# A change to a kernel

A Trainium2 kernel in raw Bass. Each change is traced through the code before it is run; then its result is given, and at the end why.

## The inputs

The reference program's inputs, by name, type and shape:

~~~text
x: float32 [1250, 512]
src: int32 [20000]
dst: int32 [20000]
L0_gnn_fc_w: float32 [512, 512]
L0_gnn_fc_b: float32 [512]
L0_gnn_w1_1: float32 [512, 512]
L0_gnn_w2_1: float32 [512, 512]
L0_gnn_b_1: float32 [512]
L0_gnn_w1_2: float32 [512, 512]
L0_gnn_w2_2: float32 [512, 512]
L0_gnn_b_2: float32 [512]
L0_ffn_W_f: float32 [1024, 512]
L0_ffn_b_f: float32 [512]
L0_ffn_W_i: float32 [1024, 512]
L0_ffn_b_i: float32 [512]
L0_ffn_W_c: float32 [1024, 512]
L0_ffn_b_c: float32 [512]
L0_ffn_W_o: float32 [1024, 512]
L0_ffn_b_o: float32 [512]
~~~

## The kernel

This version passes the check below. Parts that the changes do not touch are left out, as marked.

~~~python
from contextlib import ExitStack
import math
import concourse.bass as bass
from concourse import mybir
F32 = mybir.dt.float32
BF16 = mybir.dt.bfloat16
I32 = mybir.dt.int32
I16 = mybir.dt.int16
ALU = mybir.AluOpType
ACT = mybir.ActivationFunctionType
AX = mybir.AxisListType
P = 128
BANKS = 8
BANK = 512
ALPHA = 0.1
LAMBDA = 1.0
EPS = 1e-5
def gnn_lstm_kernel(nc, x, src, dst, fc_w, fc_b, w1_1, w2_1, b_1, w1_2, w2_2, b_2,
                    W_f, b_f, W_i, b_i, W_c, b_c, W_o, b_o, out):
    N, D = x.shape
    E = src.shape[0]
    K = D // P
    R = 125
    T = N // R
    EP = E // (2 * R)
    G = 4 * K
    NBLK = [(a, min(BANK, N - a)) for a in range(0, N, BANK)]
    B = len(NBLK)
    PER = BANK // R
    CB = -(-T // PER)
    DEG_AT = (T - PER * (CB - 1)) * R
    HOT = T * R + P - R + 3
    assert T * R == N and EP * 2 * R == E and T % 2 == 0 and EP <= P and 2 * CB < BANKS
    with ExitStack() as ctx:
        def sb(name, shape, dt=F32):
            return ctx.enter_context(nc.sbuf_tensor(name, shape, dt))
        def sem(name):
# ... lines 38 to 50 stand in the diff
        W_END = W_AT + 3 * HALF
        END = max(W_END, NORM_AT + N)
        arena_at = -(-nc.sbuf_base // 32) * 32
        arena = sb("arena", [P, END])
        def region(at, n, parts=P):
# ... lines 56 to 75 stand in the diff
        edge_c = early(4 * EP, R).rearrange("p (s h e) -> p s h e", s=2, h=2)
        iota = early(HOT // 2, R).bitcast(I16)
        hot_src = [early(HOT // 2, R).bitcast(BF16) for h in range(4)]
        hot_dst = [early((R + 1) // 2, R).bitcast(BF16)[:, 0:R] for h in range(4)]
        block_counts = [early(N, R) for h in range(2)]
        zeros = early(BANK // 2, R).bitcast(BF16)
# ... lines 82 to 93 left out
        zT = region(ROWS_AT, G * N).rearrange("p (g n) -> p g n", g=G)
        wx = region(WX_AT, G * D).rearrange("p (k g d) -> p k g d", k=K, g=4)
        xT = region(XT_AT, K * N).rearrange("p (k n) -> p k n", k=K)
        w_part = [region(W_AT + n * HALF, HALF).bitcast(BF16).rearrange("p (k g d) -> p k g d", k=K, g=4)
                  for n in range(3)]
        SLOTS = 3
        split = [region(SPLIT_AT + n * D, D) for n in range(SLOTS)]
        WIN = 418
        WINS = [(a, min(WIN, N - a) if a == 0 else 416) for a in (0, 418, 834)]
        assert sum(w for _, w in WINS) == N
# ... lines 104 to 114 left out
        hT = region(W_AT + HALF, K * N).rearrange("p (k n) -> p k n", k=K)
# ... lines 116 to 120 left out
        ident = sb("ident", [P, P])
# ... lines 122 to 125 left out
        most = sb("most", [1, 1])
        many_flag = sb("many_flag", [1, 1], I32)
        norm_c = sb("norm_c", [P, T])
        bias_r = sb("bias_r", [3 * K + G, P])
        bias = sb("bias", [P, 3 * K + G])
        stats = sb("stats", [P, T, 6])
        mv = sb("mv", [P, T, 2])
        rstd = sb("rstd", [P, T])
# ... lines 134 to 144 left out
        ps = ctx.enter_context(nc.psum_tensor("ps", [P, BANKS, BANK], F32))
# ... lines 146 to 149 left out
        wx_in = sem("wx_in")
# ... lines 151 to 163 left out
        squares_ready = sem("squares_ready")
        scale_ready = sem("scale_ready")
# ... lines 166 to 172 stand in the diff
        part3_ready = sem("part3_ready")
        hot_used = sem("hot_used")
        counted = sem("counted")
        block_out = sem("block_out")
        filled = [sem(f"filled{b}") for b in range(BANKS)]
        emptied = [sem(f"emptied{b}") for b in range(BANKS)]
        chained = sem("chained")
        stat_ready = sem("stat_ready")
        var_ready = sem("var_ready")
        std_ready = sem("std_ready")
        root_ready = sem("root_ready")
        norm_ready = sem("norm_ready")
# ... lines 185 to 193 left out
        ln_rows = sem("ln_rows")
        state_out = sem("state_out")
        rest_taken = sem("rest_taken")
        piece_in = [sem(f"piece_in{n}") for n in range(SLOTS)]
        high_ready = sem("high_ready")
        rest_ready = sem("rest_ready")
        mid_ready = sem("mid_ready")
        low_ready = sem("low_ready")
# ... lines 202 to 211 left out
        oper_ready = sem("oper_ready")
        diff_step = sem("diff_step")
# ... lines 214 to 242 stand in the diff
            def __init__(self, source, parts, keep, taken, to):
                self.source = source
                self.parts = parts
                self.keep = keep
                self.taken = taken
                self.to = to
        A, D_, E_ = 0, 2, 3
        def all_sweeps(eng, sweep, before=None):
            before = before or {}
            sweep(0, Sweep(None, (), False, (), 0))
            with eng.Fori(0, 2) as r:
                sweep(r * 2 + 1, Sweep(0, (0,), False, (), 1))
# ... lines 255 to 266 left out
        def _(sp):
            for s, e in ((0, src), (1, dst)):
                sp.dma_start(edge_i[s], e.rearrange("(p t) -> p t", p=EP)).then_inc(edges_in, 16)
            sp.dma_start(xr, x.rearrange("(t p) d -> p t d", p=R)).then_inc(x_in, 16)
            at = 0
            for b in (fc_b, b_1, b_2, b_f, b_i, b_o, b_c):
                sp.dma_start(bias_r[at:at + K, :], b.rearrange("(k p) -> k p", p=P)).then_inc(bias_in, 16)
# ... lines 274 to 293 stand in the diff
            with sp.If(sp.value_load(flag[0:1, 0:1], min_val=0, max_val=1) != 0):
                sp.dma_start(region(ROWS_AT, G * N), zx_kept).then_inc(zx_back, 16)
                for g, w in enumerate((W_f, W_i, W_o, W_c)):
                    sp.dma_start(wh[:, :, g, :], w[D:2 * D, :].rearrange("(k p) d -> p k d", p=P)).then_inc(wh_in, 16)
            out_v = out.rearrange("(t p) d -> p t d", p=R)
            for t in range(T):
                wait_emptied(sp, "out", t)
                sp.dma_start(out_v[:, t, :], xr[:, t, :]).then_inc(stored, 16)
            sp.wait_ge(stored, 16 * T)
        @block.gpsimd
        def _(pool):
            nc.gpsimd.memset(ident[:, :], 0.0).then_inc(consts, 1)
# ... lines 306 to 322 left out
            nc.gpsimd.tensor_scalar(rstd[0:R, :], sums[0:R, 1, :], 1.0 / D, EPS, ALU.mult, ALU.add)\
                .then_inc(var_ready, 1)
            for half in range(2):
                nc.gpsimd.memset(block_counts[half], 0.0).then_inc(counts_split, 1)
            with pool.Fori(0, T // 2) as np_:
                for half in range(2):
                    n = np_ * 2 + half
# ... lines 330 to 337 stand in the diff
                nc.gpsimd.tensor_tensor(row_part[2][:, n % T, :], left[n % 2], row_part[1][:, n % T, :],
                                        ALU.subtract).then_inc(part3_ready, 1)
            def sweep(s, sw):
                for i in range(U + 1):
                    if i < U:
                        g = gate[i % LIVE][:, :, 0:WINS[i // K][1]]
                        pool.wait_ge(unit_gated, s * (2 * U) + (2 * i + 2))
                        nc.gpsimd.tensor_tensor(g[:, 1, :], g[:, 1, :], g[:, 3, :], ALU.mult).then_inc(ig_ready, 1)
                    if i >= 1:
# ... lines 347 to 350 left out
                        if sw.to is None:
# ... lines 352 to 354 left out
                            nc.gpsimd.tensor_tensor(g[:, 2, :], hT[:, j, a:a + w], oper[A][:, j, 1 + a:1 + a + w],
                                                    ALU.subtract).then_inc(hidden_ready, 1)
# ... lines 357 to 365 left out
        def _(pe):
            pe.wait_ge(consts, 8)
            pe.wait_ge(edges_f, 2)
            for s in range(2):
                for h in range(2):
                    mm = nc.tensor.transpose(ps[0:R, BANKS - 1, (2 * s + h) * EP:(2 * s + h + 1) * EP],
                                             edge_f[s][:, h * R:(h + 1) * R], ident[0:EP, 0:EP])
            mm.then_inc(edges_turned, 1)
            pe.wait_ge(zeros_ready, 1)
            pe.wait_ge(spans_ready, 1)
            with pe.Fori(0, T // 2) as np_:
                for half in range(2):
# ... lines 378 to 386 left out
                    with pe.Fori(0, count) as i:
                        for k in range(4):
# ... lines 389 to 391 left out
                            for m in range(T):
                                mm = nc.tensor.matmul(ps[:, CB * half + m // PER, m % PER * R:(m % PER + 1) * R],
                                                      hot_src[k][:, m * R:m * R + P], hot_dst[k],
                                                      start=False, stop=False, skip_group_check=True)
                            mm.then_inc(hot_used, 1)
                    nc.tensor.matmul(ps[:, CB * half, 0:1], zeros[:, 0:P], zeros[:, 0:1],
# ... lines 398 to 400 left out
            fill(nc.tensor.transpose(bank("bias", 0)[:, 0:3 * K + G], bias_r[:, :], ident[0:3 * K + G, 0:3 * K + G]),
                 "bias", 0)
            pe.wait_ge(w_in, 16 * 5)
            for o in range(K):
                for i in range(K):
# ... lines 406 to 437 stand in the diff
                    for i in range(K * B):
                        f, (a, w) = i // B, NBLK[i % B]
                        wait_bank(pe, stage, i)
                        for s in range(T):
                            for m in range(6):
                                mm = nc.tensor.matmul(bank(stage, i)[:, 0:w],
                                                      row_part[m // 2][:, s, f * P:(f + 1) * P],
                                                      adj[m % 2][:, s, a:a + w], start=(s == 0 and m == 0),
                                                      stop=(s == T - 1 and m == 5))
                        fill(mm, stage, i)
                with pe.Else():
                    for f in range(K):
                        for n in range(B):
                            wait_bank(pe, stage, f * B + n)
                        for s in range(T):
                            pe.wait_ge(part3_ready, n_before + s + 1)
                            for m in range(3):
                                for n, (a, w) in enumerate(NBLK):
                                    mm = nc.tensor.matmul(bank(stage, f * B + n)[:, 0:w],
                                                          row_part[m][:, s, f * P:(f + 1) * P],
                                                          adj[0][:, s, a:a + w], start=(s == 0 and m == 0),
# ... lines 459 to 505 stand in the diff
                    j = i % K
                    if j == 0:
                        pe.wait_ge(oper_ready, s * U + (i + K - U))
                    pe.wait_ge(z_added, s * U + (i + 1 - U))
                    for q in range(4):
                        for n, part in enumerate(sw.parts):
                            for k in range(K):
                                mm = nc.tensor.matmul(ps[:, 4 * (j % 2) + q, 0:w],
                                                      w_part[part][:, k, q, j * P:(j + 1) * P],
                                                      oper[sw.source][:, k, a:a + w], start=(n + k == 0),
                                                      stop=(n == len(sw.parts) - 1 and k == K - 1))
# ... lines 517 to 524 stand in the diff
            pe.wait_ge(flag_ready, 1)
            with pe.If(pe.value_load(flag[0:1, 0:1], min_val=0, max_val=1) != 0):
                pe.wait_ge(wh_in, 16 * 4)
                with pe.Fori(0, N) as t:
                    pe.wait_ge(h_ready, t + 2)
                    for g in range(G):
                        for k in range(K):
                            mm = nc.tensor.matmul(ps[:, 0, g:g + 1], wh[:, k, g // K, (g % K) * P:(g % K + 1) * P],
# ... lines 533 to 561 stand in the diff
                    .then_inc(sums_ready, 1)
            act.wait_ge(means_ready, 1)
            act.wait_ge(sums_ready, T)
# ... lines 565 to 571 stand in the diff
                    act.wait_ge(counted, n + 1)
                    act.wait_ge(counts_split, n + 1)
                    for b in range(CB):
# ... lines 575 to 580 stand in the diff
            for t in range(T):
                nc.scalar.activation(rows[:, t, :], xr[:, t, :], ACT.Identity, bias=minus_mean[0:R, t:t + 1],
                                     scale=rstd[0:R, t:t + 1]).then_inc(ln_rows, 1)
# ... lines 584 to 614 stand in the diff
                nc.scalar.activation(g[:, 3, :], g[:, 2, :], ACT.Square, accum_out=change[:, 0, l:l + 1])
                nc.scalar.activation(g[:, 1, :], g[:, 0, :], ACT.Square, accum_out=change[:, 1, l:l + 1])\
                    .then_inc(oper_ready, 1)
            def sweep(s, sw):
                for i in range(U + 1):
                    if i < U:
                        a, w = WINS[i // K]
                        g = gate[i % LIVE][:, :, 0:w]
                        if sw.parts:
                            act.wait_ge(z_added, s * U + (i + 3 - U))
                        elif i >= LIVE:
                            act.wait_ge(oper_ready, i - LIVE + 1)
                        if sw.keep:
                            act.wait_ge(oper_ready, s * U + (i - LIVE + 1))
                        z = g if sw.parts and not sw.keep else z4[:, :, i % K, a:a + w]
                        nc.scalar.activation(g[:, 0:3, :], z[:, 0:3, :], ACT.Sigmoid).then_inc(unit_gated, 1)
                        nc.scalar.activation(g[:, 3, :], z[:, 3, :], ACT.Tanh).then_inc(unit_gated, 1)
                    if i >= 1:
                        w = WINS[(i - 1) // K][1]
# ... lines 634 to 636 left out
                    if i >= 2 and sw.to is None:
                        squared(i - 2)
# ... lines 639 to 646 stand in the diff
                with act.Fori(0, N) as t:
                    act.wait_ge(z_ready, t + 1)
                    nc.scalar.activation(gates[:, 0:3 * K], z_now[:, 0:3 * K], ACT.Sigmoid).then_inc(act_ready, 1)
                    nc.scalar.activation(gates[:, 3 * K:G], z_now[:, 3 * K:G], ACT.Tanh).then_inc(act_ready, 1)
# ... lines 651 to 653 left out
        def _(dve):
            link_n = [0]
            def link(ins):
# ... lines 657 to 673 stand in the diff
                for t in range(T):
                    n = n_before + t
                    dve.wait_ge(part1_ready, n + 1)
                    if n >= 2:
                        dve.wait_ge(part3_ready, n - 1)
                    empty(nc.vector.scalar_tensor_tensor(out=left[t % 2], in0=bank(stage, t)[0:R, :],
                                                         scalar=norm_c[0:R, t:t + 1], in1=row_part[0][:, t, :],
                                                         op0=ALU.mult, op1=ALU.subtract), stage, t)
            def sums_out(stage):
                for f in range(K):
                    for n, (a, w) in enumerate(NBLK):
                        wait_filled(dve, stage, f * B + n)
# ... lines 686 to 706 left out
            nc.vector.tensor_copy(edge_c.rearrange("p s h e -> p (s h e)"),
                                  ps[0:R, BANKS - 1, 0:4 * EP]).then_inc(edges_ready, 1)
# ... lines 709 to 738 left out
            dve.wait_ge(std_ready, 1)
            nc.vector.reciprocal(rstd[0:R, :], rstd[0:R, :]).then_inc(scale_ready, 1)
# ... lines 741 to 745 left out
            wait_filled(dve, "bias", 0)
            empty(nc.vector.tensor_copy(bias[:, :], bank("bias", 0)[:, 0:3 * K + G]), "bias", 0)
            for o in range(K):
                wait_filled(dve, "fct", o)
# ... lines 750 to 752 left out
            nc.vector.reciprocal(norm_b, norm_b).then_inc(norm_ready, 1)
            dve.wait_ge(counts_split, T + 2)
            for t in range(T):
                wait_filled(dve, "xT", t)
                empty(nc.vector.tensor_copy(colA[:, :, t * R:(t + 1) * R],
                                            bank("xT", t)[:, 0:K * R].rearrange("p (k r) -> p k r", k=K)), "xT", t)
            wait_filled(dve, "norm", 0)
            ins = nc.vector.tensor_copy(norm_c[0:R, :], bank("norm", 0)[0:R, 0:T])
            empty(ins, "norm", 0)
            wait_emptied(dve, "norm", 0)
            dve.wait_ge(w_in, 16 * 5)
            n = 0
            for layer, pair in ((1, (w11, w21)), (2, (w12, w22))):
                beta = math.log(LAMBDA / layer + 1.0)
                for w, c in zip(pair, (1.0, ALPHA)):
# ... lines 768 to 770 left out
                    for k in range(K):
                        d = w[:, k, k * P:(k + 1) * P]
                        nc.vector.scalar_tensor_tensor(out=d, in0=ident[:, :], scalar=c * (1.0 - beta), in1=d,
                                                       op0=ALU.mult, op1=ALU.add).then_inc(folded, 1)
# ... lines 775 to 815 stand in the diff
            for n in range(2):
                nc.vector.memset(change[:, n, :], 0.0).then_inc(z_added, 1)
            diffs = [0]
            def sweep(s, sw):
                for i in range(U + 2):
                    if i < U and sw.parts:
                        a, w = WINS[i // K]
                        half = 4 * (i % K % 2)
                        z = z4[:, :, i % K, a:a + w]
                        dve.wait_ge(oper_ready, s * U + (i - LIVE + 1))
                        dve.wait_ge(unit_summed, s * U + (i + 1 - U))
                        nc.vector.tensor_tensor(z if sw.keep else gate[i % LIVE][:, :, 0:w], z,
                                                ps[:, half:half + 4, 0:w], ALU.add).then_inc(z_added, 1)
                    if 1 <= i <= U:
                        l = i - 1
                        w, j = WINS[l // K][1], l % K
                        g = gate[l % LIVE][:, :, 0:w]
                        last = WINS[l // K - 1][1]
# ... lines 834 to 837 left out
                        nc.vector.tensor_tensor_scan(cells[:, j, 0:w], g[:, 0, :], g[:, 1, :],
                                                     0.0 if l < K else cells[:, j, last - 1:last],
                                                     ALU.mult, ALU.add).then_inc(cells_ready, 1)
                    if i >= 2 and sw.taken:
# ... lines 842 to 855 left out
                        for n, o in enumerate(sw.taken):
# ... lines 857 to 861 left out
                            ins.then_inc(oper_ready if final else diff_step, 1)
# ... lines 863 to 877 left out
            nc.vector.tensor_reduce(far[:, :], ps[0:1, 0, 0:P], AX.X, ALU.max).then_inc(diff_step, 1)
# ... lines 879 to 882 left out
            with dve.If(dve.value_load(flag[0:1, 0:1], min_val=0, max_val=1) != 0):
# ... lines 884 to 887 left out
                with dve.Fori(0, N) as t:
                    dve.wait_ge(gates_ready, t + 1)
                    z_t = zT[:, :, bass.ds(t, 1)].rearrange("p g o -> p (g o)")
                    nc.vector.tensor_tensor(z_now[:, :], z_t, ps[:, 0, 0:G], ALU.add).then_inc(z_ready, 1)
# ... lines 892 to 921 left out
~~~

## The check

Each version is built for the chip and then run in the instruction-level simulator with its race detector on. The run must end, and the outputs must be finite and agree with the reference within bounds. A version can fail by a data race, a semaphore race, a deadlock, NaN or inf, wrong values, a read of memory that it has not written, or a refusal by the build. The simulator fills memory that was never written with NaN and refuses most reads of bytes that still belong to an earlier tile.

## Change 1, to the kernel above

~~~diff
--- before.py
+++ after.py
@@ -38,13 +38,15 @@
             return ctx.enter_context(nc.semaphore(name))
         X_AT = 0
         ROWS_AT = X_AT + T * D
-        GW_AT = ROWS_AT + T * D
-        GNN_W_AT = GW_AT + 2 * K * D
+        LEFT_AT = ROWS_AT + 3 * T * D // 2
+        GNN_W_AT = LEFT_AT + 2 * D
         A_AT = GNN_W_AT + 4 * K * D
-        COL_AT = A_AT + T * N
-        NORM_AT = COL_AT + 3 * K * N
         SPLIT_AT = ROWS_AT + G * N
         WX_AT = SPLIT_AT + 3 * D
+        COL_AT = max(A_AT + T * N, WX_AT + G * D)
+        NORM_AT = COL_AT + 3 * K * N
+        FCW_AT = NORM_AT - K * D
+        FCT_AT = FCW_AT - K * D
         XT_AT = WX_AT + G * D
         W_AT = XT_AT + K * N
         HALF = K * G * P // 2
@@ -56,20 +58,20 @@
             return arena[0:parts, at:at + n]
         xr = region(X_AT, T * D, R).rearrange("p (t d) -> p t d", t=T)
         rows = region(ROWS_AT, T * D, R).rearrange("p (t d) -> p t d", t=T)
-        fcw, fct = [region(GW_AT + n * K * D, K * D).rearrange("p (k d) -> p k d", k=K) for n in range(2)]
+        fcw, fct = [region(a, K * D).rearrange("p (k d) -> p k d", k=K) for a in (FCW_AT, FCT_AT)]
         w11, w21, w12, w22 = [region(GNN_W_AT + n * K * D, K * D).rearrange("p (k d) -> p k d", k=K)
                               for n in range(4)]
         adj = [region(A_AT + n * T * N // 2, T * N // 2, R).bitcast(BF16).rearrange("p (t n) -> p t n", t=T)
                for n in range(2)]
         row_part = [region(ROWS_AT + n * T * D // 2, T * D // 2, R).bitcast(BF16)
                     .rearrange("p (t d) -> p t d", t=T) for n in range(3)]
-        left = [region(ROWS_AT + 3 * T * D // 2 + n * D, D, R) for n in range(2)]
+        left = [region(LEFT_AT + n * D, D, R) for n in range(2)]
         colA, h0T, aggT = [region(COL_AT + n * K * N, K * N).rearrange("p (k n) -> p k n", k=K)
                            for n in range(3)]
         at = [COL_AT]
         def early(n, parts):
             at[0] += n
-            assert at[0] <= NORM_AT
+            assert at[0] <= FCT_AT
             return region(at[0] - n, n, parts)
         edge_i = [early(2 * R, EP).bitcast(I32) for s in range(2)]
         edge_f = [early(2 * R, EP) for s in range(2)]
@@ -166,7 +168,6 @@
         degrees_ready = sem("degrees_ready")
         most_ready = sem("most_ready")
         many_ready = sem("many_ready")
-        counts_high = sem("counts_high")
         counts_split = sem("counts_split")
         part1_ready = sem("part1_ready")
         part2_ready = sem("part2_ready")
@@ -214,29 +215,45 @@
         worst_ready = sem("worst_ready")
         worst_turned = sem("worst_turned")
         flag_ready = sem("flag_ready")
-        counts = {"bias": 1, "fct": K, "xT": T, "norm": 1, "h0": K * B, "most": 1, "h0r": T,
-                  "agg1": K * B, "res1": K * B, "res1r": T, "agg2": K * B, "res2": K * B,
-                  "res2r": T, "x2T": T, "z": G * B, "out": T}
-        first, at = {}, 0
-        for name, c in counts.items():
-            first[name] = at
-            at += c
+        def turned(stage, rows_):
+            first_, second = (NBLK[0][1] // R, NBLK[1][0] + NBLK[1][1]) if B > 1 else (T, N)
+            second = second // R
+            last = K * (B - 1)
+            return ([(stage, i) for i in range(last)] + [(rows_, t) for t in range(first_)]
+                    + [(stage, i) for i in range(last, last + K // 2)] + [(rows_, t) for t in range(first_, second)]
+                    + [(stage, i) for i in range(last + K // 2, K * B)] + [(rows_, t) for t in range(second, T)])
+        def all_of(stage, n):
+            return [(stage, i) for i in range(n)]
+        GROUPS = [range(0, NBLK[0][1] // R), range(NBLK[0][1] // R, (NBLK[1][0] + NBLK[1][1]) // R),
+                  range((NBLK[1][0] + NBLK[1][1]) // R, T)]
+        X_LATE = 2
+        order = (all_of("bias", 1) + all_of("fct", K) + all_of("xT", T) + all_of("norm", 1)
+                 + turned("h0", "h0r") + all_of("most", 1) + all_of("agg1", K * B) + turned("res1", "res1r")
+                 + all_of("agg2", K * B) + turned("res2", "res2r")
+                 + [("x2T", t) for g in GROUPS[:2] for t in g] + all_of("z", X_LATE)
+                 + [("x2T", t) for t in GROUPS[2]] + all_of("z", G * B)[X_LATE:] + all_of("out", T))
+        number = {product: n for n, product in enumerate(order)}
+        assert len(number) == len(order)
         def bank(stage, i):
-            return ps[:, (first[stage] + i) % BANKS, :]
+            return ps[:, number[stage, i] % BANKS, :]
         def wait_filled(eng, stage, i):
-            n = first[stage] + i
+            n = number[stage, i]
             eng.wait_ge(filled[n % BANKS], n // BANKS + 1)
         def wait_emptied(eng, stage, i):
-            n = first[stage] + i
+            n = number[stage, i]
             eng.wait_ge(emptied[n % BANKS], n // BANKS + 1)
+        def wait_first(eng, stage, n):
+            for i in range(n):
+                if all(number[stage, j] % BANKS != number[stage, i] % BANKS for j in range(i + 1, n)):
+                    wait_emptied(eng, stage, i)
         def wait_bank(eng, stage, i):
-            n = first[stage] + i
+            n = number[stage, i]
             if n >= BANKS:
                 eng.wait_ge(emptied[n % BANKS], n // BANKS)
         def fill(ins, stage, i):
-            ins.then_inc(filled[(first[stage] + i) % BANKS], 1)
+            ins.then_inc(filled[number[stage, i] % BANKS], 1)
         def empty(ins, stage, i):
-            ins.then_inc(emptied[(first[stage] + i) % BANKS], 1)
+            ins.then_inc(emptied[number[stage, i] % BANKS], 1)
         REST_LIMIT = 2.0 ** -5
         CHANGE_LIMIT = 2.0 ** -15
         class Sweep:
@@ -274,20 +291,17 @@
                 at += K
             for to, w in ((fcw, fc_w), (w11, w1_1), (w21, w2_1), (w12, w1_2), (w22, w2_2)):
                 sp.dma_start(to, w.rearrange("(k p) d -> p k d", p=P)).then_inc(w_in, 16)
-            for i in range(K * B - BANKS, K * B):
-                wait_emptied(sp, "agg2", i)
+            wait_first(sp, "agg2", K * B)
             for g, w in enumerate((W_f, W_i, W_o, W_c)):
                 sp.dma_start(wx[:, :, g, :], w[0:D, :].rearrange("(k p) d -> p k d", p=P)).then_inc(wx_in, 16)
-            for i in range(K * B - BANKS, K * B):
-                wait_emptied(sp, "res2", i)
+            wait_first(sp, "res2", K * B)
             for n in range(K * 4):
                 k, g = n // 4, n % 4
                 if n >= SLOTS:
                     sp.wait_ge(low_ready, n - SLOTS + 1)
                 sp.dma_start(split[n % SLOTS], (W_f, W_i, W_o, W_c)[g][D + k * P:D + (k + 1) * P, :])\
                     .then_inc(piece_in[n % SLOTS], 16)
-            for i in range(G * B - BANKS, G * B):
-                wait_emptied(sp, "z", i)
+            wait_first(sp, "z", G * B)
             sp.dma_start(zx_kept, region(ROWS_AT, G * N)).then_inc(zx_saved, 16)
             sp.wait_ge(zx_saved, 16)
             sp.wait_ge(flag_ready, 1)
@@ -330,8 +344,6 @@
                     pool.wait_ge(block_out, n + 3)
                     block_ = block_counts[half].rearrange("p (m d) -> p m d", m=T)
                     high, low = [a[:, :, bass.ds(n * R, R)] for a in adj]
-                    nc.gpsimd.tensor_copy(high, block_).then_inc(counts_high, 1)
-                    pool.wait_ge(counts_high, n + 1)
                     nc.gpsimd.tensor_tensor(low, block_, high, ALU.subtract).then_inc(counts_split, 1)
             for n in range(2 * T):
                 pool.wait_ge(part2_ready, n + 1)
@@ -406,32 +418,38 @@
                     mm = nc.tensor.transpose(bank("fct", o)[:, i * P:(i + 1) * P], fcw[:, o, i * P:(i + 1) * P],
                                              ident[:, :])
                 fill(mm, "fct", o)
-            def to_columns(stage):
-                for t in range(T):
-                    wait_bank(pe, stage, t)
-                    for k in range(K):
-                        mm = nc.tensor.transpose(bank(stage, t)[:, k * R:(k + 1) * R],
-                                                 rows[:, t, k * P:(k + 1) * P], ident[0:R, 0:R])
-                    fill(mm, stage, t)
-            def to_rows(stage, cols, ready):
-                for i in ready:
-                    wait_emptied(pe, *i)
-                for t in range(T):
-                    wait_bank(pe, stage, t)
-                    for k in range(K):
-                        mm = nc.tensor.transpose(bank(stage, t)[0:R, k * P:(k + 1) * P],
-                                                 cols[:, k, t * R:(t + 1) * R], ident[:, :])
-                    fill(mm, stage, t)
-            def dense(stage, pairs):
-                for f in range(K):
-                    for n, (a, w) in enumerate(NBLK):
-                        wait_bank(pe, stage, f * B + n)
-                        for j, (wt, cols) in enumerate(pairs):
-                            for k in range(K):
-                                mm = nc.tensor.matmul(bank(stage, f * B + n)[:, 0:w], wt[:, k, f * P:(f + 1) * P],
-                                                      cols[:, k, a:a + w], start=(j + k == 0),
-                                                      stop=(j == len(pairs) - 1 and k == K - 1))
-                        fill(mm, stage, f * B + n)
+            def tile_to_columns(stage, t):
+                wait_bank(pe, stage, t)
+                for k in range(K):
+                    mm = nc.tensor.transpose(bank(stage, t)[:, k * R:(k + 1) * R],
+                                             rows[:, t, k * P:(k + 1) * P], ident[0:R, 0:R])
+                fill(mm, stage, t)
+            def tile_to_rows(stage, t, cols):
+                wait_bank(pe, stage, t)
+                for k in range(K):
+                    mm = nc.tensor.transpose(bank(stage, t)[0:R, k * P:(k + 1) * P],
+                                             cols[:, k, t * R:(t + 1) * R], ident[:, :])
+                fill(mm, stage, t)
+            def dense(stage, rows_, pairs, out_cols, sources):
+                for st, i in turned(stage, rows_):
+                    if st == rows_:
+                        for m in range(((i + 1) * R - 1) // BANK + 1):
+                            for f in range(K):
+                                wait_emptied(pe, stage, m * K + f)
+                        tile_to_rows(rows_, i, out_cols)
+                        continue
+                    n, f = i // K, i % K
+                    a, w = NBLK[n]
+                    wait_bank(pe, stage, i)
+                    for j, (wt, cols) in enumerate(pairs):
+                        if f == 0:
+                            for source in sources[j](n):
+                                wait_emptied(pe, *source)
+                        for k in range(K):
+                            mm = nc.tensor.matmul(bank(stage, i)[:, 0:w], wt[:, k, f * P:(f + 1) * P],
+                                                  cols[:, k, a:a + w], start=(j + k == 0),
+                                                  stop=(j == len(pairs) - 1 and k == K - 1))
+                    fill(mm, stage, i)
             def gather(stage, n_before):
                 with pe.If(pe.value_load(many_flag[0:1, 0:1], min_val=0, max_val=1) != 0):
                     pe.wait_ge(part3_ready, n_before + T)
@@ -459,47 +477,50 @@
                                                           stop=(s == T - 1 and m == 2))
                                     if s == T - 1 and m == 2:
                                         fill(mm, stage, f * B + n)
-            pe.wait_ge(ln_rows, T)
-            to_columns("xT")
+            for t in range(T):
+                pe.wait_ge(ln_rows, t + 1)
+                tile_to_columns("xT", t)
             wait_bank(pe, "norm", 0)
             pe.wait_ge(norm_ready, 1)
             for t in range(T):
                 mm = nc.tensor.transpose(bank("norm", 0)[0:R, t:t + 1], norm_b[0:1, t * R:(t + 1) * R],
                                          ident[0:1, 0:1])
             fill(mm, "norm", 0)
-            for t in range(T):
-                wait_emptied(pe, "xT", t)
-            dense("h0", [(fct, colA)])
+            def x_tiles(n):
+                a, w = NBLK[n]
+                return [("xT", t) for t in range((a + w - 1) // R + 1)]
+            def h0_before(n):
+                return []
+            def agg_block(stage):
+                return lambda n: [(stage, f * B + n) for f in range(K)]
+            dense("h0", "h0r", [(fct, colA)], h0T, [x_tiles])
             pe.wait_ge(most_ready, 1)
             wait_bank(pe, "most", 0)
             fill(nc.tensor.transpose(bank("most", 0)[0:1, 0:R], most_of[0:R, :], ident[0:R, 0:R]), "most", 0)
-            to_rows("h0r", h0T, [("h0", i) for i in range(K * B)])
             pe.wait_ge(many_ready, 1)
             pe.wait_ge(counts_split, T + 2)
             gather("agg1", 0)
             pe.wait_ge(folded, 4 * (1 + K))
-            for i in range(K * B):
-                wait_emptied(pe, "agg1", i)
-            dense("res1", [(w11, aggT), (w21, h0T)])
-            to_rows("res1r", colA, [("res1", i) for i in range(K * B)])
+            dense("res1", "res1r", [(w21, h0T), (w11, aggT)], colA, [h0_before, agg_block("agg1")])
             gather("agg2", T)
-            for i in range(K * B):
-                wait_emptied(pe, "agg2", i)
-            dense("res2", [(w12, aggT), (w22, h0T)])
-            to_rows("res2r", colA, [("res2", i) for i in range(K * B)])
-            pe.wait_ge(ln_rows, 2 * T)
-            to_columns("x2T")
-            pe.wait_ge(wx_in, 16 * 4)
-            for t in range(T):
-                wait_emptied(pe, "x2T", t)
-            for g in range(G):
-                for n, (a, w) in enumerate(NBLK):
-                    wait_bank(pe, "z", g * B + n)
-                    for k in range(K):
-                        mm = nc.tensor.matmul(bank("z", g * B + n)[:, 0:w],
-                                              wx[:, k, g // K, (g % K) * P:(g % K + 1) * P],
-                                              xT[:, k, a:a + w], start=(k == 0), stop=(k == K - 1))
-                    fill(mm, "z", g * B + n)
+            dense("res2", "res2r", [(w22, h0T), (w12, aggT)], colA, [h0_before, agg_block("agg2")])
+            for i, (stage, t) in enumerate(order[number["x2T", 0]:number["z", G * B - 1] + 1]):
+                if stage == "x2T":
+                    pe.wait_ge(ln_rows, T + t + 1)
+                    tile_to_columns(stage, t)
+                    continue
+                if t == 0:
+                    pe.wait_ge(wx_in, 16 * 4)
+                n, g = t // G, t % G
+                a, w = NBLK[n]
+                if g == 0:
+                    for m in range((a + w - 1) // R + 1):
+                        wait_emptied(pe, "x2T", m)
+                wait_bank(pe, "z", t)
+                for k in range(K):
+                    mm = nc.tensor.matmul(bank("z", t)[:, 0:w], wx[:, k, g // K, (g % K) * P:(g % K + 1) * P],
+                                          xT[:, k, a:a + w], start=(k == 0), stop=(k == K - 1))
+                fill(mm, "z", t)
             def sweep(s, sw):
                 for i in range(U if sw.parts else 0):
                     a, w = WINS[i // K]
@@ -517,8 +538,7 @@
                     mm.then_inc(unit_summed, 1)
             pe.wait_ge(low_ready, 4 * K)
             pe.wait_ge(started, 3)
-            for i in range(G * B - BANKS, G * B):
-                wait_emptied(pe, "z", i)
+            wait_first(pe, "z", G * B)
             all_sweeps(pe, sweep, {10: lambda: pe.wait_ge(started, 4)})
             pe.wait_ge(worst_ready, 1)
             nc.tensor.transpose(ps[0:1, 0, 0:P], worst[:, 0:1], ident[:, :]).then_inc(worst_turned, 1)
@@ -533,29 +553,36 @@
                                                   h_now[:, k:k + 1], start=(k == 0), stop=(k == K - 1))
                     mm.then_inc(gates_ready, 1)
                 pe.wait_ge(hT_ready, N)
-            to_rows("out", hT, [])
+            for t in range(T):
+                tile_to_rows("out", t, hT)
         @block.scalar
         def _(act):
-            def roots(n):
+            def roots(n, tiles):
                 act.wait_ge(var_ready, n)
-                nc.scalar.activation(rstd[0:R, :], rstd[0:R, :], ACT.Sqrt).then_inc(std_ready, 1)
-            def columns_out(stage, to, func, b):
-                for f in range(K):
-                    for n, (a, w) in enumerate(NBLK):
-                        wait_filled(act, stage, f * B + n)
-                        empty(nc.scalar.activation(to[:, f, a:a + w], bank(stage, f * B + n)[:, 0:w], func,
-                                                   bias=bias[:, b + f:b + f + 1]), stage, f * B + n)
-            def parts_out(stage):
-                for t in range(T):
-                    wait_filled(act, stage, t)
-                    nc.scalar.activation(row_part[0][:, t, :], bank(stage, t)[0:R, :], ACT.Copy,
-                                         scale=norm_c[0:R, t:t + 1]).then_inc(part1_ready, 1)
-                    if t:
-                        second_part(stage, t - 1)
-                second_part(stage, T - 1)
+                r = rstd[0:R, tiles[0]:tiles[-1] + 1]
+                nc.scalar.activation(r, r, ACT.Sqrt).then_inc(std_ready, 1)
+            def column_out(stage, i, to, func, b):
+                n, f = i // K, i % K
+                a, w = NBLK[n]
+                wait_filled(act, stage, i)
+                empty(nc.scalar.activation(to[:, f, a:a + w], bank(stage, i)[:, 0:w], func,
+                                           bias=bias[:, b + f:b + f + 1]), stage, i)
+            def first_part(stage, t):
+                wait_filled(act, stage, t)
+                nc.scalar.activation(row_part[0][:, t, :], bank(stage, t)[0:R, :], ACT.Copy,
+                                     scale=norm_c[0:R, t:t + 1]).then_inc(part1_ready, 1)
             def second_part(stage, t):
                 wait_emptied(act, stage, t)
                 nc.scalar.copy(row_part[1][:, t, :], left[t % 2]).then_inc(part2_ready, 1)
+            def dense_out(stage, rows_, to, func, b):
+                for st, i in turned(stage, rows_):
+                    if st == stage:
+                        column_out(stage, i, to, func, b)
+                        continue
+                    first_part(rows_, i)
+                    if i > 0:
+                        second_part(rows_, i - 1)
+                second_part(rows_, T - 1)
             act.wait_ge(x_in, 16)
             for t in range(T):
                 nc.scalar.activation(rows[:, t, :], xr[:, t, :], ACT.Identity, accum_out=sums[0:R, 0, t:t + 1])\
@@ -565,7 +592,7 @@
             for t in range(T):
                 nc.scalar.activation(rows[:, t, :], xr[:, t, :], ACT.Square, bias=minus_mean[0:R, t:t + 1],
                                      accum_out=sums[0:R, 1, t:t + 1]).then_inc(squares_ready, 1)
-            roots(1)
+            roots(1, range(T))
             with act.Fori(0, T // 2) as np_:
                 for half in range(2):
                     n = np_ * 2 + half
@@ -575,6 +602,8 @@
                         k = min(PER, T - b * PER)
                         nc.scalar.copy(block_counts[half][:, b * PER * R:(b * PER + k) * R],
                                        ps[0:R, CB * half + b, 0:k * R])
+                        nc.scalar.copy(adj[0][:, b * PER:b * PER + k, bass.ds(n * R, R)],
+                                       ps[0:R, CB * half + b, 0:k * R].rearrange("p (m d) -> p m d", m=k))
                     nc.scalar.copy(norm_b[:, bass.ds(n * R, R)],
                                    ps[:, CB * half + CB - 1, DEG_AT:DEG_AT + R]).then_inc(block_out, 1)
             act.wait_ge(scale_ready, 2)
@@ -584,31 +613,45 @@
             act.wait_ge(degrees_ready, 1)
             nc.scalar.activation(norm_b, norm_b, ACT.Sqrt).then_inc(root_ready, 1)
             wait_emptied(act, "bias", 0)
-            columns_out("h0", h0T, ACT.Identity, 0)
             wait_emptied(act, "norm", 0)
-            parts_out("h0r")
-            columns_out("res1", colA, ACT.Relu, K)
-            parts_out("res1r")
-            columns_out("res2", colA, ACT.Relu, 2 * K)
-            roots(2)
-            for t in range(T):
+            dense_out("h0", "h0r", h0T, ACT.Identity, 0)
+            dense_out("res1", "res1r", colA, ACT.Relu, K)
+            for i in range(K * (B - 1)):
+                column_out("res2", i, colA, ACT.Relu, 2 * K)
+            roots(2, GROUPS[0])
+            for i in range(K * (B - 1), K * B):
+                column_out("res2", i, colA, ACT.Relu, 2 * K)
+            roots(3, GROUPS[1])
+            def second_split(m):
+                act.wait_ge(rest_ready, m + 1)
+                nc.scalar.copy(w_part[1][:, m // 4, m % 4, :], split[m % SLOTS]).then_inc(mid_ready, 1)
+            def x_out(t):
                 wait_filled(act, "x2T", t)
                 empty(nc.scalar.copy(xT[:, :, t * R:(t + 1) * R],
                                      bank("x2T", t)[:, 0:K * R].rearrange("p (k r) -> p k r", k=K)), "x2T", t)
+            def z_out(i):
+                n, g = i // G, i % G
+                a, w = NBLK[n]
+                wait_filled(act, "z", i)
+                empty(nc.scalar.activation(zT[:, g, a:a + w], bank("z", i)[:, 0:w], ACT.Identity,
+                                           bias=bias[:, 3 * K + g:3 * K + g + 1]), "z", i)
+            for t in GROUPS[0]:
+                x_out(t)
+            roots(4, GROUPS[2])
+            for t in GROUPS[1]:
+                x_out(t)
             m = 0
-            for g in range(0, G, 2):
-                for n, (a, w) in enumerate(NBLK):
-                    wait_filled(act, "z", g * B + n)
-                    empty(nc.scalar.activation(zT[:, g, a:a + w], bank("z", g * B + n)[:, 0:w], ACT.Identity,
-                                               bias=bias[:, 3 * K + g:3 * K + g + 1]), "z", g * B + n)
-                    if m < 4 * K:
-                        act.wait_ge(piece_in[m % SLOTS], 16 * (m // SLOTS + 1))
-                        nc.scalar.copy(w_part[0][:, m // 4, m % 4, :], split[m % SLOTS]).then_inc(high_ready, 1)
-                    if 1 <= m <= 4 * K:
-                        act.wait_ge(rest_ready, m)
-                        nc.scalar.copy(w_part[1][:, (m - 1) // 4, (m - 1) % 4, :], split[(m - 1) % SLOTS])\
-                            .then_inc(mid_ready, 1)
-                    m += 1
+            for i in range(0, G * B, 2):
+                if i == X_LATE:
+                    for t in GROUPS[2]:
+                        x_out(t)
+                z_out(i)
+                if m < 4 * K:
+                    act.wait_ge(piece_in[m % SLOTS], 16 * (m // SLOTS + 1))
+                    nc.scalar.copy(w_part[0][:, m // 4, m % 4, :], split[m % SLOTS]).then_inc(high_ready, 1)
+                if 1 <= m <= 4 * K:
+                    second_split(m - 1)
+                m += 1
             def squared(l):
                 g = gate[l % LIVE][:, :, 0:WINS[l // K][1]]
                 act.wait_ge(rest_taken, l + 1)
@@ -639,8 +682,7 @@
                 if sw.to is None:
                     squared(U - 1)
             act.wait_ge(started, 3)
-            for i in range(G * B - BANKS, G * B):
-                wait_emptied(act, "z", i)
+            wait_first(act, "z", G * B)
             all_sweeps(act, sweep)
             act.wait_ge(flag_ready, 1)
             with act.If(act.value_load(flag[0:1, 0:1], min_val=0, max_val=1) != 0):
@@ -657,17 +699,24 @@
                 link_n[0] += 1
                 ins.then_inc(chained, 1)
                 dve.wait_ge(chained, link_n[0])
-            def normalize(n):
-                for t in range(T):
+            def normalize(n, tiles):
+                for t in tiles:
+                    wait_filled(dve, "res2r", t)
+                    empty(nc.vector.tensor_tensor(xr[:, t, :], xr[:, t, :], bank("res2r", t)[0:R, :], ALU.add),
+                          "res2r", t)
+                for t in tiles:
+                    wait_emptied(dve, "res2r", t)
                     nc.vector.bn_stats(stats[0:R, t, :], xr[:, t, :]).then_inc(stat_ready, 1)
-                dve.wait_ge(stat_ready, T)
-                for t in range(T):
+                dve.wait_ge(stat_ready, tiles[-1] + 1)
+                for t in tiles:
                     ins = nc.vector.bn_aggr(mv[0:R, t, :], stats[0:R, t, :])
                 link(ins)
-                nc.vector.tensor_scalar(rstd[0:R, :], mv[0:R, :, 1], EPS, None, ALU.add).then_inc(var_ready, 1)
+                r = rstd[0:R, tiles[0]:tiles[-1] + 1]
+                nc.vector.tensor_scalar(r, mv[0:R, tiles[0]:tiles[-1] + 1, 1], EPS, None, ALU.add)\
+                    .then_inc(var_ready, 1)
                 dve.wait_ge(std_ready, n)
-                link(nc.vector.reciprocal(rstd[0:R, :], rstd[0:R, :]))
-                for t in range(T):
+                link(nc.vector.reciprocal(r, r))
+                for t in tiles:
                     nc.vector.tensor_scalar(rows[:, t, :], xr[:, t, :], mv[0:R, t, 0:1], rstd[0:R, t:t + 1],
                                             ALU.subtract, ALU.mult).then_inc(ln_rows, 1)
             def left_out(stage, n_before):
@@ -775,41 +824,36 @@
                         n += 1
             nc.vector.tensor_reduce(most_of[0:R, :], adj[0].rearrange("p t n -> p (t n)"), AX.X, ALU.max)\
                 .then_inc(most_ready, 1)
+            dve.wait_ge(norm_ready, 1)
+            left_out("h0r", 0)
             wait_filled(dve, "most", 0)
             empty(nc.vector.tensor_reduce(most[:, :], bank("most", 0)[0:1, 0:R], AX.X, ALU.max), "most", 0)
             wait_emptied(dve, "most", 0)
             nc.vector.tensor_scalar(many_flag[:, :], most[:, :], 255.0, None, ALU.is_gt).then_inc(many_ready, 1)
-            dve.wait_ge(norm_ready, 1)
-            left_out("h0r", 0)
             sums_out("agg1")
             left_out("res1r", T)
             sums_out("agg2")
-            for t in range(T):
-                wait_filled(dve, "res2r", t)
-                empty(nc.vector.tensor_tensor(xr[:, t, :], xr[:, t, :], bank("res2r", t)[0:R, :], ALU.add),
-                      "res2r", t)
-            for t in range(T):
-                wait_emptied(dve, "res2r", t)
-            normalize(2)
-            m = 0
-            for g in range(1, G, 2):
-                for n, (a, w) in enumerate(NBLK):
-                    wait_filled(dve, "z", g * B + n)
-                    empty(nc.vector.tensor_scalar(zT[:, g, a:a + w], bank("z", g * B + n)[:, 0:w],
-                                                  bias[:, 3 * K + g:3 * K + g + 1], None, ALU.add),
-                          "z", g * B + n)
-                    if m < 4 * K:
-                        dve.wait_ge(high_ready, m + 1)
-                        nc.vector.tensor_tensor(split[m % SLOTS], split[m % SLOTS],
-                                                w_part[0][:, m // 4, m % 4, :], ALU.subtract).then_inc(rest_ready, 1)
-                    if 1 <= m <= 4 * K:
-                        l = m - 1
-                        dve.wait_ge(mid_ready, m)
-                        nc.vector.tensor_tensor(w_part[2][:, l // 4, l % 4, :], split[l % SLOTS],
-                                                w_part[1][:, l // 4, l % 4, :], ALU.subtract).then_inc(low_ready, 1)
-                    m += 1
-            for i in range(G * B - BANKS, G * B):
-                wait_emptied(dve, "z", i)
+            for n, tiles in enumerate(GROUPS):
+                normalize(2 + n, tiles)
+            def z_out(i):
+                n, g = i // G, i % G
+                a, w = NBLK[n]
+                wait_filled(dve, "z", i)
+                empty(nc.vector.tensor_scalar(zT[:, g, a:a + w], bank("z", i)[:, 0:w],
+                                              bias[:, 3 * K + g:3 * K + g + 1], None, ALU.add), "z", i)
+            def third_split(m):
+                dve.wait_ge(mid_ready, m + 1)
+                nc.vector.tensor_tensor(w_part[2][:, m // 4, m % 4, :], split[m % SLOTS],
+                                        w_part[1][:, m // 4, m % 4, :], ALU.subtract).then_inc(low_ready, 1)
+            for m, i in enumerate(range(1, G * B, 2)):
+                z_out(i)
+                if m < 4 * K:
+                    dve.wait_ge(high_ready, m + 1)
+                    nc.vector.tensor_tensor(split[m % SLOTS], split[m % SLOTS],
+                                            w_part[0][:, m // 4, m % 4, :], ALU.subtract).then_inc(rest_ready, 1)
+                if 1 <= m <= 4 * K:
+                    third_split(m - 1)
+            wait_first(dve, "z", G * B)
             dve.wait_ge(low_ready, 4 * K)
             for o in range(3):
                 nc.vector.memset(oper[o][:, :, 0:1], 0.0).then_inc(started, 1)
~~~

### Trace

1. Hunks in order.
 - Layout: `GW_AT` goes, `LEFT_AT` is added, `COL_AT` becomes a max, and `FCW_AT`/`FCT_AT` move below `NORM_AT`. `early` is bounded by `FCT_AT`.
 - Semaphores: `counts_high` removed.
 - PSUM ring: `first` becomes `order`/`number`, with `turned`, `GROUPS`, `X_LATE` and `wait_first`.
 - SP: three bank loops become `wait_first`.
 - Pool: the copy to `high` goes.
 - PE: `dense` interleaves transposes to rows, `pairs` swap, and `z` runs block-major.
 - ACT: `adj[0]` is written from PSUM, `dense_out` is interleaved, and `roots` works per group.
 - DVE: `left_out("h0r")` runs before `most`, `normalize` works per group, and `z_out` is reindexed.

2. Sizes. `WINS` sums to N=1250, so T=10, B=3 (512, 512, 226), PER=4, CB=3. `left_out` pairs a 512-wide bank with D, so D=512, K=4, G=16.
 - Offsets in floats: ROWS 5120, LEFT 12800, GNN_W 13824, A 22016, SPLIT 25120, WX 26656, COL = max(34516, 34848) = 34848, NORM 49848, FCW 47800, FCT 45752.
 - XT is 34848, W 39848, HALF 4096, W_END 52136. END was 52136 before too, so nothing grows.
 - The printed `early` calls take about 7660 of 10904 floats at the most (EP=128). Lines 82 to 93 are left out, so any further `early` there is not visible.

3. Do the moved tiles collide?
 - `row_part` ends at 12800 where `left` starts, and `left` ends at 13824 where `w11` starts.
 - `fcw`/`fct` lie inside `aggT` (44848..49848). `aggT` is first written by `sums_out("agg1")`, which waits for agg1 fills. PE issues those after the h0 matmuls that read `fct`, and the Trainium skill's TensorE page says matmuls complete in program order.
 - `xT` now equals `colA`. `x_out(t)` waits for the x2T fill, which PE issues after every res2r read of `colA`. These aliases are all ordered.

4. ACT writes `adj[0]` itself. Who orders the readers? The new copy sits before the `norm_b` copy that carries `.then_inc(block_out, 1)`, and ACT is strict FIFO.
 - Pool keeps `pool.wait_ge(block_out, n + 3)` before `ALU.subtract` reads `high`. The base of that count is not printed but is unchanged.
 - PE and DVE reach `adj[0]` after `counts_split` T+2, which Pool increments after that wait.
 - ACT reads PSUM as fp32 and writes bf16 to SBUF, which is legal. Source and target are both [R, k, R]: k=4, 4, 2.
 - The removed `counts_high` wait ordered only the removed copy.

5. Bank ring for h0 with base s: h0 0..7 at s..s+7; h0r 0..3 at s+8..s+11; h0 8,9 at s+12,13; h0r 4..7 at s+14..17; h0 10,11 at s+18,19; h0r 8,9 at s+20,21.
 - First: h0r 0 needs h0 0..3 emptied, which ACT does in the same order.
 - Middle: h0 10 needs s+10, h0r 2, emptied by `left_out`, which needs `part3_ready` 1, so `second_part(0)`. ACT runs that right after `first_part(1)`.
 - `left_out(5)` needs part 3 of tile 3, so `second_part(3)`, which follows `first_part(4)`. Tile 4 sits at s+14 and needs s+6, already emptied.
 - Last: tile 8 needs blocks 0 to 2, since 1124//512=2. ACT empties h0 10,11 after rows 7, and PE fills them before row 8. No cycle here.

6. `most` after `left_out`: `most_ready` is raised before `left_out`. PE fills `most` after h0r 9, and DVE reads it after `left_out(9)`. PE waits `many_ready` before `gather`. The DVE chain never needs agg1.

7. `dense("res1")` begins with `w21`, `h0T` and waits for agg1 in the middle of the accumulation. Is `h0T` ready? PE already waited for every h0 emptying before h0r 8.
 - For n=0 the sources are agg1 0, 4·0.. as `f * B + n`: 0, 3, 6, 9, which matches `sums_out` numbering.
 - `sums_out` needs only agg1 fills, so the held bank blocks nobody. Start is at `j + k == 0` and stop at the last pair, one group per bank.

8. res2 against the groups. ACT empties 0..7, then `roots(2)` waits `var_ready` 2. DVE needs res2r 0..3, whose banks s+8..11 need res2 0..3 emptied: done.
 - ACT then takes 8..11. PE's res2 10 needs s+10 (res2r 2), emptied in the first loop of `normalize(2)`.
 - `roots(3)` needs res2r 4..7 added. Those need res2 up to 7 for data; bank s+16 needs res2r 0.
 - x2T 0 is s+22 and needs res2r 4. x2T 6 at s+28 needs res2r 8, emptied by `normalize(4)`, which follows std 3.
 - ACT's `x_out` 0..3 needs only `normalize(2)` rows and res2r 4..7 emptied; then `roots(4)` lets `normalize(4)` finish. x2T 8 needs T+9 and bank s+24, x2T 2. Progress holds.

9. Counts. `var_ready`: Pool 1, DVE 2, 3, 4, against `roots` 1 to 4. `stat_ready`: 4, 8, 10 against `tiles[-1] + 1`. `ln_rows`: ACT supplies 1..10, DVE 11..20, matching `T + t + 1`. Slices of `rstd` are disjoint between groups; `link` fences the reciprocal before `rows` reads it.

10. Can early z writes destroy unread `rows`? `zT` starts at 5120 as `rows` does. z 0 writes 5120..5632 and z 1 writes 6370..6882; tiles 8, 9 of `rows` are 9216..10240.
 - g=3 would touch tile 8 (8870..9382), but z 3 is filled after x2T 8, 9 in PE order. Tiles 0..7 are transposed before z 0. The pair `X_LATE = 2` is therefore safe.
 - z 0 waits tiles 0..4, z 16 waits 0..8, z 32 all ten.

11. `rows` over `row_part`: `normalize` starts after res2r fills, after agg2 on PE, after all of part 3. `left[t % 2]` still waits `part3_ready` n-1 for n≥2.

12. `wait_first` for res2: bank offsets 0..7, then 4, 5, 2, 3; the last uses are 0, 1, 6, 7, 8, 9, 10, 11, so every use is covered. For agg2 and z it gives the last eight. `wx` (26656..34848) lies over `adj`, and SP waits for agg2. `split` waits for res2, later still.

13. The weight split: ACT takes z 0, 2, .. and DVE 1, 3, ..; each has 24 trips with 16 pieces. ACT trip m needs rest m from DVE trip m-1; DVE trip m needs mid m from ACT trip m. SP piece n needs low n-2, from DVE trip n-2. `w_part` overlies `h0T`, `aggT` and `norm_b`, all last read before z. The last trip m=16 closes piece 15 on both engines.

14. Names: `at` stays a list, but SP sets its own `at = 0`. An unseen use of `first`, `counts` or `to_rows` cannot be ruled out from the print.

15. No printed line yields a fault. The riskiest access is z written into `zT` over `rows`, closed by the place of x2T 8, 9 in `order`. The residual risk is the `early` bound and the lines left out. The forecast is that the version passes.

Verdict before the run: it passes the check (chance of passing: 85 in 100).

### Result

The version passed the check.

## Why change 1 passed

A near version failed with a data race:

~~~text
RaceCondition: Single-core race (core 0)
WRITE(arena) without proper synchronization with prior op READ(arena) which is PE instruction #3481, but this WRITE is only synchronized with PE instructions through #3472.
Prior Instruction I-4482 :  PE Matmult wait:S[emptied7]>=18 out=[dt.float32@ps_set+3584:[[4096, 128], [1, 226]]] in=[dt.float32@arena_set+35872:[[52136, 128], [1, 226]], dt.float32@arena_set+26912:[[52136, 128], [1, 128]]] start_tensor_calc=True stop_tensor_calc=False tile_size=(128, 128) tile_position=(0, 0) 
Current Instruction I-8970 : DVE Memset wait:S[low_ready]>=16 out=[dt.bfloat16@arena_set+50240:[[104272, 128], [1252, 4]]] mode=Const constant=0  update:S[started]++1
~~~

From that version to this one (the hunks that bear on the fault; 5 others are left out):

~~~diff
--- before.py
+++ after.py
@@ -854,5 +846,5 @@
                 nc.vector.tensor_tensor(w_part[2][:, m // 4, m % 4, :], split[m % SLOTS],
                                         w_part[1][:, m // 4, m % 4, :], ALU.subtract).then_inc(low_ready, 1)
-            for m, i in enumerate(range(1, G * (B - 1), 2)):
+            for m, i in enumerate(range(1, G * B, 2)):
                 z_out(i)
                 if m < 4 * K:
@@ -860,7 +852,7 @@
                     nc.vector.tensor_tensor(split[m % SLOTS], split[m % SLOTS],
                                             w_part[0][:, m // 4, m % 4, :], ALU.subtract).then_inc(rest_ready, 1)
-                if m >= 1:
+                if 1 <= m <= 4 * K:
                     third_split(m - 1)
-            third_split(4 * K - 1)
+            wait_first(dve, "z", G * B)
             dve.wait_ge(low_ready, 4 * K)
             for o in range(3):
@@ -871,6 +863,4 @@
             def sweep(s, sw):
                 for i in range(U + 2):
-                    if sw.source is None and i < Z_UNITS:
-                        z_out(Z_LAST + 2 * i + 1)
                     if i < U and sw.parts:
                         a, w = WINS[i // K]
~~~

The easiest place to break is the handover of `wx` to `oper`. DVE clears the first column of each `oper` tile with `nc.vector.memset(oper[o][:, :, 0:1], 0.0)`. The message puts that first memset at bf16 50240, which is float 25120 (`SPLIT_AT`). Its four columns are 626 floats apart, so the last is at 26998. The blamed matmul reads `wx` at 26912..27039 and `xT` at 35872 = 34848+1024. That is block 2, g=2, k=0: z 34.

The near version's main DVE loop ended at `G * (B - 1)` = 32. The rest was left to the sweep, and only `low_ready` stood before the memset. Its knowledge of PE stopped at #3472. At four matmuls per z, #3481 is the first of z 34, so #3472 ends z 31.

Here DVE drains z through `range(1, G * B, 2)`. Then `wait_first(dve, "z", G * B)` waits for the last eight products, 40 to 47. Each is emptied only after its fill, and the TensorE page says matmuls complete in program order, so every z matmul has finished reading `wx`. The rule is the checker's, given by the message: a write needs a synchronised path from the earlier read.

On a chip. No chip run of this version is shown, and a pass in the simulator leaves that open.

The trace in hindsight. The forecast was right. Steps 5, 8 and 13 decided the pass by tracing the bank ring, the group order and the weight split, and their numbers recount. The trace missed the risk that the near run exposes: step 12 follows `wait_first` only on SP, and step 15 names `zT` over `rows` as riskiest. No step places `oper` over `wx` or tests the DVE wait before the memset; the definition of `oper` stands in left-out lines. The result settles the doubts of steps 2 and 14 about unseen `early` calls and unseen uses of removed names: nothing there failed in this run.

To carry over. When a change reorders the products of a bank ring or moves its drain loops, check each later write that reuses an operand's bytes for a wait that covers the last matmul reading them.
